# A change to a kernel

A Trainium2 kernel in Tile for eight cores. Each change is traced through the code before it is run; then its result is given, and at the end why.

## The inputs

From the reference program:

~~~python
kernel_name = 'mk_sandwich_d1_jaxref_r8_21cedd'
_drawn_inputs = setup_float32
def setup_float32(seed: int=0):
    np.random.seed(seed)
    _w = jnp.asarray
    def _L0_attn_setup():
        import jax, jax.numpy as jnp
        import numpy as np
        B, S, H_DIM = (2, 256, 256)
        N_HEADS, D_HEAD = (16, 128)
        key = jax.random.key(0)
        k1, k2, k3 = jax.random.split(key, 3)
        x = jax.random.normal(k1, (B, S, H_DIM), dtype=jnp.float32)
        w_qkv = jax.random.normal(k2, (H_DIM, 3 * N_HEADS * D_HEAD), dtype=jnp.float32) * 0.02
        w_o = jax.random.normal(k3, (N_HEADS * D_HEAD, H_DIM), dtype=jnp.float32) * 0.02
        return {'x': x, 'w_qkv': w_qkv, 'w_o': w_o}
    _L0_attn_in = _L0_attn_setup()
    def _L0_ffn_setup():
        import jax, jax.numpy as jnp
        import numpy as np
        EPS = 1e-08
        def _bit_quant(w):
            scale = jnp.maximum(jnp.mean(jnp.abs(w)), EPS)
            w_ternary = jnp.clip(jnp.round(w / scale), -1.0, 1.0)
            return w + jax.lax.stop_gradient(w_ternary - w)
        key = jax.random.key(0)
        k = jax.random.split(key, 5)
        emb, dff = (256, 1024)
        B, S = (4, 256)
        x = jax.random.normal(k[0], (B, S, emb), dtype=jnp.float32)
        w1 = jax.random.normal(k[1], (dff, emb), dtype=jnp.float32) * 0.02
        b1 = jax.random.normal(k[2], (dff,), dtype=jnp.float32) * 0.02
        w2 = jax.random.normal(k[3], (emb, dff), dtype=jnp.float32) * 0.02
        b2 = jax.random.normal(k[4], (emb,), dtype=jnp.float32) * 0.02
        return {'x': x, 'w1': w1, 'b1': b1, 'w2': w2, 'b2': b2}
    _L0_ffn_in = _L0_ffn_setup()
    _d = {'L0_attn_x': _L0_attn_in['x'], 'L0_attn_w_qkv': _L0_attn_in['w_qkv'], 'L0_attn_w_o': _L0_attn_in['w_o'], 'L0_ffn_w1': _L0_ffn_in['w1'], 'L0_ffn_b1': _L0_ffn_in['b1'], 'L0_ffn_w2': _L0_ffn_in['w2'], 'L0_ffn_b2': _L0_ffn_in['b2']}
    _x0 = _d['L0_attn_x']
    _d['L0_attn_x'] = jax.random.normal(jax.random.fold_in(jax.random.key(0), 1), (1, 2048, 256), dtype=_x0.dtype)
    del _x0
    return _d
def setup_float32(seed=0):
    import zlib
    import numpy as np
    out = dict(_drawn_inputs(seed))
    spreads = {}
    factors = {'L0_ffn_b1': 64.0, 'L0_ffn_b2': 64.0}
    for name, (base, spread) in spreads.items():
        noise = np.random.default_rng([zlib.crc32(name.encode()), seed]).standard_normal(out[name].shape)
        drawn = base * np.exp(spread * noise) if base else spread * noise
        out[name] = jnp.asarray(drawn.astype(out[name].dtype))
    for name, factor in factors.items():
        out[name] = (out[name] * factor).astype(out[name].dtype)
    return out
def setup_inputs():
    return {k: jnp.asarray(v).astype(jnp.bfloat16) for k, v in setup_float32(0).items()}
~~~

## The kernel

This version passes the check below.

~~~python
import concourse.bass as bass
import concourse.tile as tile
from concourse import mybir
from concourse.masks import make_identity
from concourse.kernels.custom_comms.mesh import (
    tile_mesh_allgather_device,
    tile_mesh_alltoall_device,
)
F32 = mybir.dt.float32
BF16 = mybir.dt.bfloat16
I32 = mybir.dt.int32
ACTF = mybir.ActivationFunctionType
ALU = mybir.AluOpType
AX = mybir.AxisListType
ET = mybir.EngineType
GROUPS = [list(range(8))]
EPS = 1e-5
MAGIC = 12582912.0
SC = 1.0 / float(128) ** 0.5
def input_shard_spec():
    return {"L0_attn_x": (None, ("core_a", "core_b", "hbm"), None)}
def kernel(tc, ins, outs):
    nc = tc.nc
    x, wqkv, wo = ins["L0_attn_x"], ins["L0_attn_w_qkv"], ins["L0_attn_w_o"]
    w1, b1, w2, b2 = (ins["L0_ffn_" + k] for k in ("w1", "b1", "w2", "b2"))
    x, wqkv, wo, w1, w2 = x[:, :, :], wqkv[:, :], wo[:, :], w1[:, :], w2[:, :]
    b1, b2 = b1[:], b2[:]
    out = outs[0][:, :, :]
    V, A, PE, G = nc.vector, nc.scalar, nc.tensor, nc.gpsimd
    with (
        tc.sbuf_pool(name="const", bufs=1) as cp,
        tc.sbuf_pool(name="ppool", bufs=7) as pp,
        tc.sbuf_pool(name="work", bufs=4) as wk,
        tc.psum_pool(name="ps", bufs=3) as ps,
        tc.psum_pool(name="psm", bufs=1) as psm,
        tc.manual_schedule(engines={ET.PE, ET.Activation, ET.DVE, ET.Pool, ET.SP}),
    ):
        def S(shape, dt, name):
            return cp.tile(shape, dt, name=name)
        pid = nc.sync.partition_id()
        xs = S([128, 2, 256], BF16, "xs")
        xv = x.flatten().rearrange("(p t h) -> p t h", p=128, t=2)
        nc.sync.dma_start(out=xs[:, 0, :], in_=xv[:, 0, :])
        nc.scalar.dma_start(out=xs[:, 1, :], in_=xv[:, 1, :])
        A.preload_act_table_set("natural_log_exp_and_others")
        wqk = S([128, 2, 2, 256], BF16, "wqk")
        wv4 = wqkv.rearrange("(kt p) (s f) -> p kt s f", p=128, s=3)
        for s in range(2):
            nc.sync.dma_start(out=wqk[:, :, s, :], in_=wv4[:, :, s, bass.ds(pid * 256, 256)])
        wv = [S([128, 2, 1024], BF16, f"wv{i}") for i in range(2)]
        nc.sync.dma_start(out=wv[0][:], in_=wv4[:, :, 2, 0:1024])
        wot = S([128, 16, 256], BF16, "wot")
        w1t = S([128, 8, 256], BF16, "w1t")
        w2t = S([128, 2, 1024], BF16, "w2t")
        b1t = S([1, 1024], BF16, "b1t")
        b2t = S([1, 256], BF16, "b2t")
        ident = S([128, 128], BF16, "ident")
        make_identity(nc, ident[:])
        epst = S([128, 1], F32, "epst")
        V.memset(epst[:], EPS)
        ones_row = S([1, 256], BF16, "ones_row")
        V.memset(ones_row[:], 1.0)
        ones_mat = S([128, 128], F32, "ones_mat")
        V.memset(ones_mat[:], 1.0 / (1024 * 256))
        def rstd(var, name):
            ln = wk.tile([128, 1], F32, name=name + "_ln")
            A.activation(ln[:], var, ACTF.Ln, bias=epst[:])
            rs = wk.tile([128, 1], F32, name=name + "_rs")
            A.activation(rs[:], ln[:], ACTF.Exp, scale=-0.5)
            return rs
        def stats(src, name):
            st = wk.tile([128, 6], F32, name=name + "_st")
            V.bn_stats(out=st[:], in_=src)
            mv = wk.tile([128, 2], F32, name=name + "_mv")
            V.bn_aggr(out=mv[:], in_=st[:])
            return mv
        xoT = S([128, 2, 2, 128], BF16, "xoT")
        xg = [S([128, 8, 2, 128], BF16, f"xg{j}") for j in range(2)]
        xn = S([128, 2, 256], BF16, "xn")
        mvs = [stats(xs[:, j, :], "l0") for j in range(2)]
        rss = [rstd(mvs[j][:, 1:2], "l0") for j in range(2)]
        mine = [S([128, 2, 128], BF16, f"mine{j}") for j in range(2)]
        for j in range(2):
            V.tensor_scalar(out=xn[:, j, :], in0=xs[:, j, :], scalar1=mvs[j][:, 0:1], scalar2=rss[j][:],
                            op0=ALU.subtract, op1=ALU.mult)
            tp = ps.tile([128, 2, 128], BF16, name="tp", tag="s")
            for kt in range(2):
                PE.transpose(tp[:, kt, :], xn[:, j, 128 * kt:128 * kt + 128], ident[:])
            V.tensor_copy(mine[j][:], tp[:])
            A.copy(xoT[:, :, j, :], tp[:])
            tile_mesh_allgather_device(tc, xg[j][:].rearrange("p r k f -> p r (k f)"),
                                       mine[j][:].rearrange("p k f -> p (k f)"),
                                       "R p f -> S p R f", replica_groups=GROUPS)
        qT = S([128, 2, 2048], BF16, "qT")
        kT = S([128, 2, 2048], BF16, "kT")
        def proj(s, h, c, eng, tag):
            dst = (qT, kT)[s]
            pool = ps if tag == "s" else psm
            pq = pool.tile([128, 512], F32, name="pq", tag=tag)
            for kt in range(2):
                PE.matmul(pq[:], lhsT=wqk[:, kt, s, 128 * h:128 * h + 128],
                          rhs=xg[c // 2][:, 4 * (c % 2):4 * (c % 2) + 4, kt, :], start=kt == 0, stop=kt == 1)
            d = dst[:, h, 512 * c:512 * c + 512]
            return lambda: (A.copy(d, pq[:]) if eng == "A" else V.tensor_copy(d, pq[:]))
        vT = S([128, 16, 256], BF16, "vT")
        def vwork(h, eng, tag):
            pool = ps if tag == "s" else psm
            pv = pool.tile([128, 2, 256], F32, name="pv", tag=tag)
            for i in range(2):
                w = wv[(h + i) // 8]
                o = 128 * ((h + i) % 8)
                for kt in range(2):
                    PE.matmul(pv[:, i, :], lhsT=w[:, kt, o:o + 128], rhs=xoT[:, kt, :, :],
                              start=kt == 0, stop=kt == 1)
            d = vT[:, h:h + 2, :]
            return lambda: (A.copy(d, pv[:]) if eng == "A" else V.tensor_copy(d, pv[:]))
        Y = S([128, 16, 2, 256], BF16, "Y")
        def ywork(h):
            py = psm.tile([128, 2, 256], F32, name="py", tag="m")
            for j in range(2):
                PE.matmul(py[:, j, :], lhsT=vT[:, h, 128 * j:128 * j + 128], rhs=wot[:, h, :], start=True, stop=True)
            return lambda: V.tensor_copy(Y[:, h, :, :], py[:])
        w1T = S([128, 2, 8, 128], BF16, "w1T")
        w2T = S([128, 8, 256], BF16, "w2T")
        w1q = S([128, 2048], BF16, "w1q")
        w2q = S([128, 2048], BF16, "w2q")
        def tern_scale(w, name):
            asum = S([128, 1], F32, name + "as")
            V.tensor_reduce(asum[:], w, AX.X, ALU.add, apply_absolute_value=True)
            pt = psm.tile([128, 1], F32, name="pt", tag="m")
            PE.matmul(pt[:], lhsT=ones_mat[:], rhs=asum[:], start=True, stop=True)
            sc_ = S([128, 1], F32, name + "sc")
            inv = S([128, 1], F32, name + "inv")
            nsc = S([128, 1], F32, name + "nsc")
            def fin():
                V.tensor_scalar(out=sc_[:], in0=pt[:], scalar1=1e-8, scalar2=None, op0=ALU.max)
                V.reciprocal(inv[:], sc_[:])
                V.tensor_scalar(out=nsc[:], in0=sc_[:], scalar1=-1.0, scalar2=None, op0=ALU.mult)
            return fin, sc_, inv, nsc
        def tern_quant(w, dst, sc_, inv, nsc):
            cl = wk.tile([128, 2048], F32, name="cl", bufs=1)
            G.tensor_scalar(out=cl[:], in0=w, scalar1=sc_[:], scalar2=nsc[:], op0=ALU.min, op1=ALU.max)
            G.tensor_scalar(out=cl[:], in0=cl[:], scalar1=inv[:], scalar2=MAGIC, op0=ALU.mult, op1=ALU.add)
            G.tensor_scalar(out=dst[:], in0=cl[:], scalar1=-MAGIC, scalar2=1.0, op0=ALU.add, op1=ALU.mult)
        def w1tr(kt):
            tp = psm.tile([128, 8, 128], BF16, name="tpw", tag="m")
            for ft in range(8):
                PE.transpose(tp[:, ft, :], w1q[:, ft * 256 + kt * 128:ft * 256 + kt * 128 + 128], ident[:])
            return lambda: V.tensor_copy(w1T[:, kt, :, :], tp[:])
        def w2tr(g):
            tp = psm.tile([128, 4, 2, 128], BF16, name="tpw2", tag="m")
            for i in range(4):
                for dt in range(2):
                    ft = 4 * g + i
                    PE.transpose(tp[:, i, dt, :], w2q[:, dt * 1024 + ft * 128:dt * 1024 + ft * 128 + 128], ident[:])
            return lambda: V.tensor_copy(w2T[:, 4 * g:4 * g + 4, :].rearrange("p i (dt d) -> p i dt d", dt=2), tp[:])
        for h in range(0, 8, 2):
            vwork(h, "A" if h % 4 else "V", "s")()
        proj(1, 0, 0, "V", "s")()
        proj(0, 0, 0, "A", "s")()
        proj(1, 0, 1, "V", "s")()
        G.tensor_copy(wv[1][0:1, 0, 0:1], xg[1][0:1, 0, 0, 0:1])
        nc.sync.dma_start(out=wv[1][:], in_=wv4[:, :, 2, 1024:2048])
        nc.sync.dma_start(out=wot[:], in_=wo.rearrange("(h d) n -> d h n", d=128))
        nc.sync.dma_start(out=w1t[:], in_=w1.rearrange("(t p) d -> p t d", p=128))
        nc.sync.dma_start(out=w2t[:], in_=w2.rearrange("(t p) f -> p t f", p=128))
        nc.sync.dma_start(out=b1t[:], in_=b1.unsqueeze(0))
        nc.sync.dma_start(out=b2t[:], in_=b2.unsqueeze(0))
        cacc = psm.tile([128, 32], F32, name="cacc", tag="cacc")
        csend = [S([128, 8, 2], F32, f"csend{h}") for h in range(2)]
        crecv = [S([128, 8, 2], F32, f"crecv{h}") for h in range(2)]
        sc_t, P_t, rz_t, zp_t = {}, {}, {}, {}
        state = {"first": True}
        def scores(s):
            i, half = divmod(s, 2)
            h, q = divmod(i, 16)
            sc = ps.tile([128, 1024], F32, name="sc", tag="s")
            for jj in range(2):
                o = 1024 * half + 512 * jj
                PE.matmul(sc[:, 512 * jj:512 * jj + 512], lhsT=qT[:, h, 128 * q:128 * q + 128],
                          rhs=kT[:, h, o:o + 512], start=True, stop=True)
            sc_t[s] = sc
        def on_act(i):
            return i < 2 or i % 16 >= 14 or i % 3 == 2
        def expo(s):
            i, half = divmod(s, 2)
            if half == 0:
                P_t[i] = pp.tile([128, 2048], BF16, name="P")
                if on_act(i):
                    zp_t[i] = wk.tile([128, 2], F32, name="zp", bufs=6)
            kw = dict(accum_out=zp_t[i][:, half:half + 1]) if on_act(i) else {}
            A.activation(P_t[i][:, 1024 * half:1024 * half + 1024], sc_t.pop(s)[:], ACTF.Exp, scale=SC, **kw)
        def zwork(i):
            z = wk.tile([128, 1], F32, name="z")
            if on_act(i):
                V.tensor_tensor(z[:], zp_t[i][:, 0:1], zp_t[i][:, 1:2], ALU.add)
            else:
                zs = wk.tile([128, 2048], BF16, name="zs", bufs=1)
                V.tensor_scalar(out=zs[:], in0=P_t[i][:], scalar1=1.0, scalar2=0.0, op0=ALU.mult, op1=ALU.add,
                                accum_out=z[:])
            rzb = wk.tile([128, 1], BF16, name="rzb", bufs=6)
            with nc.allow_low_precision("bf16 matmul operand"):
                V.reciprocal(rzb[:], z[:])
            rz_t[i] = rzb
        def colsum(i):
            h, q = divmod(i, 16)
            P, rzb = P_t.pop(i), rz_t.pop(i)
            for t in range(16):
                PE.matmul(cacc[:, 16 * h + t:16 * h + t + 1], lhsT=P[:, 128 * t:128 * t + 128],
                          rhs=rzb[:], start=state["first"], stop=q == 15, skip_group_check=True)
                state["first"] = False
        def send(h):
            V.tensor_copy(csend[h][:].rearrange("p r j -> p j r"), cacc[:, 16 * h:16 * h + 16].rearrange("p (j r) -> p j r", j=2))
            tile_mesh_alltoall_device(tc, crecv[h][:], csend[h][:], replica_groups=GROUPS)
        hold = {}
        def ts1():
            fin, *hold["w1"] = tern_scale(w1t[:].rearrange("p t d -> p (t d)"), "w1")
            return fin
        def ts2():
            tern_quant(w1t[:].rearrange("p t d -> p (t d)"), w1q, *hold["w1"])
            fin, *hold["w2"] = tern_scale(w2t[:].rearrange("p t f -> p (t f)"), "w2")
            return fin
        def tq2():
            tern_quant(w2t[:].rearrange("p t f -> p (t f)"), w2q, *hold["w2"])
            return lambda: None
        fill = []
        fill += [(4, lambda: proj(0, 0, 1, "V", "m"))]
        fill += [(4, lambda h=h: vwork(h, "V", "m")) for h in (8, 10)]
        fill += [(4, lambda: proj(0, 0, 2, "V", "m"))]
        fill += [(4, lambda h=h: vwork(h, "V", "m")) for h in (12, 14)]
        fill += [(4, lambda: proj(0, 0, 3, "V", "m"))]
        fill += [(4, lambda c=c: proj(1, 1, c, "V", "m")) for c in range(4)]
        fill += [(4, lambda: proj(0, 1, 0, "V", "m"))]
        fill += [(4, ts1), (4, ts2), (4, tq2)]
        fill += [(4, lambda h=h: ywork(h)) for h in range(0, 5)]
        fill += [(4, lambda c=c: proj(0, 1, c, "V", "m")) for c in (1, 2, 3)]
        fill += [(4, lambda h=h: ywork(h)) for h in range(5, 10)]
        fill += [(4, lambda kt=kt: w1tr(kt)) for kt in range(2)]
        fill += [(4, lambda g=g: w2tr(g)) for g in range(2)]
        fill += [(4, lambda h=h: ywork(h)) for h in range(10, 16)]
        po_h = {}
        def diagA(j):
            if j == 0:
                po_h["po"] = psm.tile([128, 2, 256], F32, name="po", tag="m")
            po = po_h["po"]
            for hh in range(8):
                dg = wk.tile([128, 128], BF16, name="dg", bufs=8)
                V.tensor_scalar(out=dg[:], in0=ident[:], scalar1=crecv[0][:, hh, j:j + 1], scalar2=None, op0=ALU.mult)
                PE.matmul(po[:, j, :], lhsT=dg[:], rhs=Y[:, 2 * hh, j, :], start=(hh == 0 and j == 0), stop=False,
                          skip_group_check=True)
            return lambda: None
        fill += [(56, lambda: diagA(0)), (58, lambda: diagA(1))]
        LAG = 3
        scores(0)
        proj(1, 0, 2, "V", "s")()
        proj(1, 0, 3, "A", "s")()
        scores(1)
        pend = None
        for s in range(64):
            i, half = divmod(s, 2)
            if s + 2 < 64:
                scores(s + 2)
            expo(s)
            if half == 0 and i >= LAG:
                colsum(i - LAG)
                if i - LAG == 15:
                    send(0)
            if pend is not None:
                pend()
                pend = None
            if half == 0 and i >= 1:
                zwork(i - 1)
            if fill and s >= fill[0][0]:
                if half == 1 or on_act(i - 1) or len(fill) > (64 - s) * 0.72:
                    pend = fill.pop(0)[1]()
        if pend is not None:
            pend()
        for f in fill:
            f[1]()()
        zwork(31)
        for i in range(32 - LAG, 32):
            colsum(i)
        send(1)
        po = po_h["po"]
        x1 = S([128, 2, 256], F32, "x1")
        x2 = S([128, 2, 256], BF16, "x2")
        ph = [ps.tile([128, 8, 128], F32, name=f"ph{j}", tag="s") for j in range(2)]
        for j in range(2):
            for ft in range(8):
                PE.matmul(ph[j][:, ft, :], lhsT=b1t[:, 128 * ft:128 * ft + 128], rhs=ones_row[:, 0:128],
                          start=ft % 4 == 0, stop=False, skip_group_check=True)
        for j in range(2):
            for hh in range(8):
                dg = wk.tile([128, 128], BF16, name="dg", bufs=8)
                c = crecv[1][:, hh, j:j + 1]
                if j == 0 or hh < 3:
                    V.tensor_scalar(out=dg[:], in0=ident[:], scalar1=c, scalar2=None, op0=ALU.mult)
                else:
                    A.activation(dg[:], ident[:], ACTF.Copy, scale=c)
                PE.matmul(po[:, j, :], lhsT=dg[:], rhs=Y[:, 2 * hh + 1, j, :], start=False, stop=hh == 7,
                          skip_group_check=True)
        nmr = [None, None]
        for j in range(2):
            mv = stats(po[:, j, :], "l1")
            rs = rstd(mv[:, 1:2], "l1")
            V.scalar_tensor_tensor(out=x1[:, j, :], in0=po[:, j, :], scalar=rs[:], in1=xs[:, j, :], op0=ALU.mult, op1=ALU.add)
            nmr[j] = wk.tile([128, 1], F32, name="nmr")
            V.tensor_tensor(nmr[j][:], mv[:, 0:1], rs[:], ALU.mult)
        x2T = [S([128, 2, 128], BF16, f"x2T{j}") for j in range(2)]
        for j in range(2):
            mv = stats(x1[:, j, :], "l2")
            rs = rstd(mv[:, 1:2], "l2")
            V.tensor_scalar(out=x2[:, j, :], in0=x1[:, j, :], scalar1=mv[:, 0:1], scalar2=rs[:],
                            op0=ALU.subtract, op1=ALU.mult)
            tp = psm.tile([128, 2, 128], BF16, name="tp2", tag="m")
            for kt in range(2):
                PE.transpose(tp[:, kt, :], x2[:, j, 128 * kt:128 * kt + 128], ident[:])
            V.tensor_copy(x2T[j][:], tp[:])
            G.tensor_scalar(out=x1[:, j, :], in0=x1[:, j, :], scalar1=nmr[j][:], scalar2=None, op0=ALU.subtract)
        A.preload_act_table_set("gelu_and_others")
        gT = [S([128, 8, 128], BF16, f"gT{j}") for j in range(2)]
        for j in range(2):
            for ft in range(8):
                for kt in range(2):
                    PE.matmul(ph[j][:, ft, :], lhsT=w1T[:, kt, ft, :], rhs=x2T[j][:, kt, :], start=False, stop=kt == 1,
                              skip_group_check=True)
            A.activation(gT[j][:], ph[j][:], ACTF.Gelu)
        A.preload_act_table_set("natural_log_exp_and_others")
        res = [S([128, 256], BF16, f"res{j}") for j in range(2)]
        every = [S([128, 8, 256], BF16, f"every{j}") for j in range(2)]
        ov = out.flatten().rearrange("(r p t h) -> t p r h", r=8, p=128, t=2)
        pf = psm.tile([128, 2, 256], F32, name="pf", tag="cacc")
        for j in range(2):
            PE.matmul(pf[:, j, :], lhsT=ones_row[:, 0:128], rhs=b2t[:], start=j == 0, stop=False, skip_group_check=True)
        for j in range(2):
            for ft in range(8):
                PE.matmul(pf[:, j, :], lhsT=gT[j][:, ft, :], rhs=w2T[:, ft, :], start=False, stop=ft == 7,
                          skip_group_check=True)
        for j in range(2):
            mv = stats(pf[:, j, :], "l3")
            rs = rstd(mv[:, 1:2], "l3")
            t = wk.tile([128, 256], F32, name="lt")
            V.tensor_scalar(out=t[:], in0=pf[:, j, :], scalar1=mv[:, 0:1], scalar2=rs[:],
                            op0=ALU.subtract, op1=ALU.mult)
            V.tensor_tensor(res[j][:], t[:], x1[:, j, :], ALU.add)
            tile_mesh_allgather_device(tc, every[j][:], res[j][:], "R p f -> S p R f", replica_groups=GROUPS)
            nc.sync.dma_start(out=ov[j], in_=every[j][:])
~~~

## The check

Each version is built for the chip and then run in the instruction-level simulator with its race detector on. The run must end, and the outputs must be finite and agree with the reference within bounds. A version can fail by a data race, a semaphore race, a deadlock, NaN or inf, wrong values, a read of memory that it has not written, or a refusal by the build. The simulator fills memory that was never written with NaN and refuses most reads of bytes that still belong to an earlier tile. Tile gives a tile its slot at its first write; tiles of one tag take their slots in the order in which the code first writes them, while other ready work may be reordered; a deadlock over slots is found when the kernel is built. The race detector takes semaphore waits and drains, with what follows from them, as order. Queue order serves between TensorE's matmuls and transposes, except in the row-tile case below; on another engine it does not order a compute instruction's write after an earlier compute instruction's read, whatever the distance. It also counts as data races, when nothing orders them, two engines on one PSUM bank and 32-partition quadrant, reads included; two matmuls from different row tiles of one tiling mode into one bank and quadrant; and two Pool instructions in which different Q7 cores both read or both write the same 16 partitions, the cores being counted from each operand's start partition. A wait on an engine's compute instruction covers its earlier compute instructions. Most reads of SBUF or PSUM bytes last written under another tensor's name are refused, padding included.

## Change 1, to the kernel above

~~~diff
--- before.py
+++ after.py
@@ -29,20 +29,22 @@
     V, A, PE, G = nc.vector, nc.scalar, nc.tensor, nc.gpsimd
     with (
         tc.sbuf_pool(name="const", bufs=1) as cp,
-        tc.sbuf_pool(name="ppool", bufs=7) as pp,
+        tc.sbuf_pool(name="ppool", bufs=8) as pp,
         tc.sbuf_pool(name="work", bufs=4) as wk,
         tc.psum_pool(name="ps", bufs=3) as ps,
-        tc.psum_pool(name="psm", bufs=1) as psm,
+        tc.psum_pool(name="psm", bufs=2) as psm,
         tc.manual_schedule(engines={ET.PE, ET.Activation, ET.DVE, ET.Pool, ET.SP}),
     ):
         def S(shape, dt, name):
             return cp.tile(shape, dt, name=name)
-        pid = nc.sync.partition_id()
         xs = S([128, 2, 256], BF16, "xs")
         xv = x.flatten().rearrange("(p t h) -> p t h", p=128, t=2)
         nc.sync.dma_start(out=xs[:, 0, :], in_=xv[:, 0, :])
         nc.scalar.dma_start(out=xs[:, 1, :], in_=xv[:, 1, :])
         A.preload_act_table_set("natural_log_exp_and_others")
+        pid = nc.sync.partition_id()
+        w1t = S([128, 8, 256], BF16, "w1t")
+        nc.sync.dma_start(out=w1t[:], in_=w1.rearrange("(t p) d -> p t d", p=128))
         wqk = S([128, 2, 2, 256], BF16, "wqk")
         wv4 = wqkv.rearrange("(kt p) (s f) -> p kt s f", p=128, s=3)
         for s in range(2):
@@ -50,7 +52,6 @@
         wv = [S([128, 2, 1024], BF16, f"wv{i}") for i in range(2)]
         nc.sync.dma_start(out=wv[0][:], in_=wv4[:, :, 2, 0:1024])
         wot = S([128, 16, 256], BF16, "wot")
-        w1t = S([128, 8, 256], BF16, "w1t")
         w2t = S([128, 2, 1024], BF16, "w2t")
         b1t = S([1, 1024], BF16, "b1t")
         b2t = S([1, 256], BF16, "b2t")
@@ -83,24 +84,26 @@
         for j in range(2):
             V.tensor_scalar(out=xn[:, j, :], in0=xs[:, j, :], scalar1=mvs[j][:, 0:1], scalar2=rss[j][:],
                             op0=ALU.subtract, op1=ALU.mult)
+        for j in range(2):
             tp = ps.tile([128, 2, 128], BF16, name="tp", tag="s")
             for kt in range(2):
                 PE.transpose(tp[:, kt, :], xn[:, j, 128 * kt:128 * kt + 128], ident[:])
             V.tensor_copy(mine[j][:], tp[:])
-            A.copy(xoT[:, :, j, :], tp[:])
             tile_mesh_allgather_device(tc, xg[j][:].rearrange("p r k f -> p r (k f)"),
                                        mine[j][:].rearrange("p k f -> p (k f)"),
-                                       "R p f -> S p R f", replica_groups=GROUPS)
+                                       "R p f -> S p R f", replica_groups=GROUPS, stream=f"xg{j}")
+            A.copy(xoT[:, :, j, :], tp[:])
         qT = S([128, 2, 2048], BF16, "qT")
         kT = S([128, 2, 2048], BF16, "kT")
-        def proj(s, h, c, eng, tag):
+        def proj(s, h, c, eng, tag, lo=0, hi=4):
             dst = (qT, kT)[s]
             pool = ps if tag == "s" else psm
-            pq = pool.tile([128, 512], F32, name="pq", tag=tag)
+            n = 128 * (hi - lo)
+            pq = pool.tile([128, n], F32, name="pq", tag=tag)
             for kt in range(2):
                 PE.matmul(pq[:], lhsT=wqk[:, kt, s, 128 * h:128 * h + 128],
-                          rhs=xg[c // 2][:, 4 * (c % 2):4 * (c % 2) + 4, kt, :], start=kt == 0, stop=kt == 1)
-            d = dst[:, h, 512 * c:512 * c + 512]
+                          rhs=xg[c // 2][:, 4 * (c % 2) + lo:4 * (c % 2) + hi, kt, :], start=kt == 0, stop=kt == 1)
+            d = dst[:, h, 512 * c + 128 * lo:512 * c + 128 * hi]
             return lambda: (A.copy(d, pq[:]) if eng == "A" else V.tensor_copy(d, pq[:]))
         vT = S([128, 16, 256], BF16, "vT")
         def vwork(h, eng, tag):
@@ -122,55 +125,58 @@
             return lambda: V.tensor_copy(Y[:, h, :, :], py[:])
         w1T = S([128, 2, 8, 128], BF16, "w1T")
         w2T = S([128, 8, 256], BF16, "w2T")
-        w1q = S([128, 2048], BF16, "w1q")
-        w2q = S([128, 2048], BF16, "w2q")
-        def tern_scale(w, name):
-            asum = S([128, 1], F32, name + "as")
-            V.tensor_reduce(asum[:], w, AX.X, ALU.add, apply_absolute_value=True)
-            pt = psm.tile([128, 1], F32, name="pt", tag="m")
-            PE.matmul(pt[:], lhsT=ones_mat[:], rhs=asum[:], start=True, stop=True)
-            sc_ = S([128, 1], F32, name + "sc")
-            inv = S([128, 1], F32, name + "inv")
-            nsc = S([128, 1], F32, name + "nsc")
-            def fin():
-                V.tensor_scalar(out=sc_[:], in0=pt[:], scalar1=1e-8, scalar2=None, op0=ALU.max)
-                V.reciprocal(inv[:], sc_[:])
-                V.tensor_scalar(out=nsc[:], in0=sc_[:], scalar1=-1.0, scalar2=None, op0=ALU.mult)
-            return fin, sc_, inv, nsc
-        def tern_quant(w, dst, sc_, inv, nsc):
-            cl = wk.tile([128, 2048], F32, name="cl", bufs=1)
-            G.tensor_scalar(out=cl[:], in0=w, scalar1=sc_[:], scalar2=nsc[:], op0=ALU.min, op1=ALU.max)
-            G.tensor_scalar(out=cl[:], in0=cl[:], scalar1=inv[:], scalar2=MAGIC, op0=ALU.mult, op1=ALU.add)
-            G.tensor_scalar(out=dst[:], in0=cl[:], scalar1=-MAGIC, scalar2=1.0, op0=ALU.add, op1=ALU.mult)
-        def w1tr(kt):
-            tp = psm.tile([128, 8, 128], BF16, name="tpw", tag="m")
+        w1r = S([128, 2, 8, 128], BF16, "w1r")
+        w2r = S([128, 8, 256], BF16, "w2r")
+        def w1tr(kt, eng, pool, tag):
+            tp = pool.tile([128, 8, 128], BF16, name="tpw", tag=tag)
             for ft in range(8):
-                PE.transpose(tp[:, ft, :], w1q[:, ft * 256 + kt * 128:ft * 256 + kt * 128 + 128], ident[:])
-            return lambda: V.tensor_copy(w1T[:, kt, :, :], tp[:])
+                PE.transpose(tp[:, ft, :], w1t[:, ft, kt * 128:kt * 128 + 128], ident[:])
+            return lambda: (A.copy(w1r[:, kt, :, :], tp[:]) if eng == "A" else V.tensor_copy(w1r[:, kt, :, :], tp[:]))
         def w2tr(g):
             tp = psm.tile([128, 4, 2, 128], BF16, name="tpw2", tag="m")
             for i in range(4):
                 for dt in range(2):
                     ft = 4 * g + i
-                    PE.transpose(tp[:, i, dt, :], w2q[:, dt * 1024 + ft * 128:dt * 1024 + ft * 128 + 128], ident[:])
-            return lambda: V.tensor_copy(w2T[:, 4 * g:4 * g + 4, :].rearrange("p i (dt d) -> p i dt d", dt=2), tp[:])
+                    PE.transpose(tp[:, i, dt, :], w2t[:, dt, ft * 128:ft * 128 + 128], ident[:])
+            return lambda: V.tensor_copy(w2r[:, 4 * g:4 * g + 4, :].rearrange("p i (dt d) -> p i dt d", dt=2), tp[:])
+        asum = [S([128, 2], F32, f"asum{i}") for i in range(2)]
+        def tern_sum(k, w, half):
+            V.tensor_reduce(asum[k][:, half:half + 1], w[:, 1024 * half:1024 * half + 1024], AX.X, ALU.add,
+                            apply_absolute_value=True)
+            return lambda: None
+        def tern_quant(k, w, dst):
+            pt = psm.tile([128, 1], F32, name="pt", tag="m")
+            for half in range(2):
+                PE.matmul(pt[:], lhsT=ones_mat[:], rhs=asum[k][:, half:half + 1], start=half == 0, stop=half == 1)
+            sc_ = S([128, 1], F32, f"tsc{k}")
+            inv = S([128, 1], F32, f"tinv{k}")
+            def fin():
+                V.tensor_scalar(out=sc_[:], in0=pt[:], scalar1=1e-8, scalar2=None, op0=ALU.max)
+                V.reciprocal(inv[:], sc_[:])
+                cl = wk.tile([128, 2048], F32, name="cl", bufs=1)
+                G.tensor_scalar(out=cl[:], in0=w, scalar1=inv[:], scalar2=MAGIC, op0=ALU.mult, op1=ALU.add)
+                G.tensor_scalar(out=cl[:], in0=cl[:], scalar1=-MAGIC, scalar2=1.0, op0=ALU.add, op1=ALU.mult)
+                G.tensor_scalar(out=dst, in0=cl[:], scalar1=1.0, scalar2=-1.0, op0=ALU.min, op1=ALU.max)
+            return fin
+        w1rv, w1qv = (t[:].rearrange("p k t f -> p (k t f)") for t in (w1r, w1T))
+        w2rv, w2qv = (t[:].rearrange("p t d -> p (t d)") for t in (w2r, w2T))
+        w1tr(0, "A", psm, "m")()
+        w1tr(1, "A", psm, "m")()
         for h in range(0, 8, 2):
             vwork(h, "A" if h % 4 else "V", "s")()
-        proj(1, 0, 0, "V", "s")()
-        proj(0, 0, 0, "A", "s")()
+        proj(0, 0, 0, "V", "s", 0, 1)()
+        proj(1, 0, 0, "A", "s")()
         proj(1, 0, 1, "V", "s")()
         G.tensor_copy(wv[1][0:1, 0, 0:1], xg[1][0:1, 0, 0, 0:1])
         nc.sync.dma_start(out=wv[1][:], in_=wv4[:, :, 2, 1024:2048])
         nc.sync.dma_start(out=wot[:], in_=wo.rearrange("(h d) n -> d h n", d=128))
-        nc.sync.dma_start(out=w1t[:], in_=w1.rearrange("(t p) d -> p t d", p=128))
         nc.sync.dma_start(out=w2t[:], in_=w2.rearrange("(t p) f -> p t f", p=128))
         nc.sync.dma_start(out=b1t[:], in_=b1.unsqueeze(0))
         nc.sync.dma_start(out=b2t[:], in_=b2.unsqueeze(0))
-        cacc = psm.tile([128, 32], F32, name="cacc", tag="cacc")
+        csum = [S([128, 16], F32, f"csum{h}") for h in range(2)]
         csend = [S([128, 8, 2], F32, f"csend{h}") for h in range(2)]
         crecv = [S([128, 8, 2], F32, f"crecv{h}") for h in range(2)]
         sc_t, P_t, rz_t, zp_t = {}, {}, {}, {}
-        state = {"first": True}
         def scores(s):
             i, half = divmod(s, 2)
             h, q = divmod(i, 16)
@@ -181,7 +187,7 @@
                           rhs=kT[:, h, o:o + 512], start=True, stop=True)
             sc_t[s] = sc
         def on_act(i):
-            return i < 2 or i % 16 >= 14 or i % 3 == 2
+            return i < 3 or i % 16 >= 14 or i % 3 == 2
         def expo(s):
             i, half = divmod(s, 2)
             if half == 0:
@@ -198,46 +204,45 @@
                 zs = wk.tile([128, 2048], BF16, name="zs", bufs=1)
                 V.tensor_scalar(out=zs[:], in0=P_t[i][:], scalar1=1.0, scalar2=0.0, op0=ALU.mult, op1=ALU.add,
                                 accum_out=z[:])
-            rzb = wk.tile([128, 1], BF16, name="rzb", bufs=6)
+            rzb = wk.tile([128, 1], BF16, name="rzb", bufs=8)
             with nc.allow_low_precision("bf16 matmul operand"):
                 V.reciprocal(rzb[:], z[:])
             rz_t[i] = rzb
-        def colsum(i):
+        def colsum(i, n):
             h, q = divmod(i, 16)
-            P, rzb = P_t.pop(i), rz_t.pop(i)
-            for t in range(16):
-                PE.matmul(cacc[:, 16 * h + t:16 * h + t + 1], lhsT=P[:, 128 * t:128 * t + 128],
-                          rhs=rzb[:], start=state["first"], stop=q == 15, skip_group_check=True)
-                state["first"] = False
-        def send(h):
-            V.tensor_copy(csend[h][:].rearrange("p r j -> p j r"), cacc[:, 16 * h:16 * h + 16].rearrange("p (j r) -> p j r", j=2))
-            tile_mesh_alltoall_device(tc, crecv[h][:], csend[h][:], replica_groups=GROUPS)
-        hold = {}
-        def ts1():
-            fin, *hold["w1"] = tern_scale(w1t[:].rearrange("p t d -> p (t d)"), "w1")
+            pc = psm.tile([128, 16], F32, name="pc", tag="m")
+            for k in range(n):
+                P, rzb = P_t.pop(i + k), rz_t.pop(i + k)
+                for t in range(16):
+                    PE.matmul(pc[:, t:t + 1], lhsT=P[:, 128 * t:128 * t + 128], rhs=rzb[:],
+                              start=k == 0 and t == 0, stop=k == n - 1, skip_group_check=True)
+            def fin():
+                if q == 0:
+                    V.tensor_copy(csum[h][:], pc[:])
+                elif q + n < 16:
+                    V.tensor_tensor(csum[h][:], pc[:], csum[h][:], ALU.add)
+                else:
+                    V.tensor_tensor(csend[h][:].rearrange("p r j -> p j r"), pc[:].rearrange("p (j r) -> p j r", j=2),
+                                    csum[h][:].rearrange("p (j r) -> p j r", j=2), ALU.add)
+                    tile_mesh_alltoall_device(tc, crecv[h][:], csend[h][:], replica_groups=GROUPS, stream=f"c{h}")
             return fin
-        def ts2():
-            tern_quant(w1t[:].rearrange("p t d -> p (t d)"), w1q, *hold["w1"])
-            fin, *hold["w2"] = tern_scale(w2t[:].rearrange("p t f -> p (t f)"), "w2")
-            return fin
-        def tq2():
-            tern_quant(w2t[:].rearrange("p t f -> p (t f)"), w2q, *hold["w2"])
-            return lambda: None
         fill = []
         fill += [(4, lambda: proj(0, 0, 1, "V", "m"))]
-        fill += [(4, lambda h=h: vwork(h, "V", "m")) for h in (8, 10)]
-        fill += [(4, lambda: proj(0, 0, 2, "V", "m"))]
-        fill += [(4, lambda h=h: vwork(h, "V", "m")) for h in (12, 14)]
-        fill += [(4, lambda: proj(0, 0, 3, "V", "m"))]
-        fill += [(4, lambda c=c: proj(1, 1, c, "V", "m")) for c in range(4)]
-        fill += [(4, lambda: proj(0, 1, 0, "V", "m"))]
-        fill += [(4, ts1), (4, ts2), (4, tq2)]
-        fill += [(4, lambda h=h: ywork(h)) for h in range(0, 5)]
-        fill += [(4, lambda c=c: proj(0, 1, c, "V", "m")) for c in (1, 2, 3)]
-        fill += [(4, lambda h=h: ywork(h)) for h in range(5, 10)]
-        fill += [(4, lambda kt=kt: w1tr(kt)) for kt in range(2)]
-        fill += [(4, lambda g=g: w2tr(g)) for g in range(2)]
-        fill += [(4, lambda h=h: ywork(h)) for h in range(10, 16)]
+        fill += [(99, lambda h=h: vwork(h, "V", "m")) for h in (8, 10)]
+        fill += [(12, lambda: proj(0, 0, 2, "V", "m"))]
+        fill += [(99, lambda h=h: vwork(h, "V", "m")) for h in (12, 14)]
+        fill += [(20, lambda: proj(0, 0, 3, "V", "m"))]
+        fill += [(28, lambda c=c: proj(1, 1, c, "V", "m")) for c in range(4)]
+        fill += [(28, lambda: proj(0, 1, 0, "V", "m"))]
+        fill += [(99, lambda: tern_sum(0, w1rv, 0)), (99, lambda: tern_sum(0, w1rv, 1))]
+        fill += [(99, lambda: tern_quant(0, w1rv, w1qv))]
+        fill += [(99, lambda g=g: w2tr(g)) for g in range(2)]
+        fill += [(36, lambda: proj(0, 1, 1, "V", "m"))]
+        fill += [(99, lambda h=h: ywork(h)) for h in range(0, 3)]
+        fill += [(44, lambda: proj(0, 1, 2, "V", "m")), (52, lambda: proj(0, 1, 3, "V", "m"))]
+        fill += [(99, lambda: tern_sum(1, w2rv, 0)), (99, lambda: tern_sum(1, w2rv, 1))]
+        fill += [(99, lambda: tern_quant(1, w2rv, w2qv))]
+        fill += [(99, lambda h=h: ywork(h)) for h in range(3, 16)]
         po_h = {}
         def diagA(j):
             if j == 0:
@@ -249,38 +254,43 @@
                 PE.matmul(po[:, j, :], lhsT=dg[:], rhs=Y[:, 2 * hh, j, :], start=(hh == 0 and j == 0), stop=False,
                           skip_group_check=True)
             return lambda: None
-        fill += [(56, lambda: diagA(0)), (58, lambda: diagA(1))]
-        LAG = 3
+        fill += [(99, lambda: diagA(0)), (99, lambda: diagA(1))]
         scores(0)
         proj(1, 0, 2, "V", "s")()
         proj(1, 0, 3, "A", "s")()
         scores(1)
-        pend = None
+        proj(0, 0, 0, "V", "s", 1, 4)()
+        pend = []
+        nfill = len(fill)
+        done = 0
+        zdone = 0
         for s in range(64):
             i, half = divmod(s, 2)
             if s + 2 < 64:
                 scores(s + 2)
             expo(s)
-            if half == 0 and i >= LAG:
-                colsum(i - LAG)
-                if i - LAG == 15:
-                    send(0)
-            if pend is not None:
-                pend()
-                pend = None
+            for f in pend:
+                f()
+            pend = []
             if half == 0 and i >= 1:
                 zwork(i - 1)
-            if fill and s >= fill[0][0]:
-                if half == 1 or on_act(i - 1) or len(fill) > (64 - s) * 0.72:
-                    pend = fill.pop(0)[1]()
-        if pend is not None:
-            pend()
+                zdone = i
+            if half == 1 and i - done >= 4:
+                pend.append(colsum(done, 2))
+                done += 2
+            want = (s - 1) * nfill / 61 - (nfill - len(fill))
+            while fill and (want > 0 or any(dl < s + 1 + k for k, (dl, _) in enumerate(fill))):
+                pend.append(fill.pop(0)[1]())
+                want -= 1
+        for f in pend:
+            f()
         for f in fill:
             f[1]()()
+        while done < 30:
+            colsum(done, 2)()
+            done += 2
         zwork(31)
-        for i in range(32 - LAG, 32):
-            colsum(i)
-        send(1)
+        colsum(30, 2)()
         po = po_h["po"]
         x1 = S([128, 2, 256], F32, "x1")
         x2 = S([128, 2, 256], BF16, "x2")
@@ -299,25 +309,26 @@
                     A.activation(dg[:], ident[:], ACTF.Copy, scale=c)
                 PE.matmul(po[:, j, :], lhsT=dg[:], rhs=Y[:, 2 * hh + 1, j, :], start=False, stop=hh == 7,
                           skip_group_check=True)
-        nmr = [None, None]
-        for j in range(2):
-            mv = stats(po[:, j, :], "l1")
-            rs = rstd(mv[:, 1:2], "l1")
-            V.scalar_tensor_tensor(out=x1[:, j, :], in0=po[:, j, :], scalar=rs[:], in1=xs[:, j, :], op0=ALU.mult, op1=ALU.add)
-            nmr[j] = wk.tile([128, 1], F32, name="nmr")
-            V.tensor_tensor(nmr[j][:], mv[:, 0:1], rs[:], ALU.mult)
         x2T = [S([128, 2, 128], BF16, f"x2T{j}") for j in range(2)]
-        for j in range(2):
-            mv = stats(x1[:, j, :], "l2")
-            rs = rstd(mv[:, 1:2], "l2")
-            V.tensor_scalar(out=x2[:, j, :], in0=x1[:, j, :], scalar1=mv[:, 0:1], scalar2=rs[:],
+        m1 = [stats(po[:, j, :], "l1") for j in range(2)]
+        r1 = [rstd(m1[j][:, 1:2], "l1") for j in range(2)]
+        m2, r2 = [None] * 2, [None] * 2
+        for j in range(2):
+            V.scalar_tensor_tensor(out=x1[:, j, :], in0=po[:, j, :], scalar=r1[j][:], in1=xs[:, j, :], op0=ALU.mult, op1=ALU.add)
+            m2[j] = stats(x1[:, j, :], "l2")
+            r2[j] = rstd(m2[j][:, 1:2], "l2")
+        A.preload_act_table_set("gelu_and_others")
+        for j in range(2):
+            V.tensor_scalar(out=x2[:, j, :], in0=x1[:, j, :], scalar1=m2[j][:, 0:1], scalar2=r2[j][:],
                             op0=ALU.subtract, op1=ALU.mult)
             tp = psm.tile([128, 2, 128], BF16, name="tp2", tag="m")
             for kt in range(2):
                 PE.transpose(tp[:, kt, :], x2[:, j, 128 * kt:128 * kt + 128], ident[:])
             V.tensor_copy(x2T[j][:], tp[:])
-            G.tensor_scalar(out=x1[:, j, :], in0=x1[:, j, :], scalar1=nmr[j][:], scalar2=None, op0=ALU.subtract)
-        A.preload_act_table_set("gelu_and_others")
+        for j in range(2):
+            nmr = wk.tile([128, 1], F32, name="nmr")
+            V.tensor_tensor(nmr[:], m1[j][:, 0:1], r1[j][:], ALU.mult)
+            V.tensor_scalar(out=x1[:, j, :], in0=x1[:, j, :], scalar1=nmr[:], scalar2=None, op0=ALU.subtract)
         gT = [S([128, 8, 128], BF16, f"gT{j}") for j in range(2)]
         for j in range(2):
             for ft in range(8):
@@ -329,19 +340,19 @@
         res = [S([128, 256], BF16, f"res{j}") for j in range(2)]
         every = [S([128, 8, 256], BF16, f"every{j}") for j in range(2)]
         ov = out.flatten().rearrange("(r p t h) -> t p r h", r=8, p=128, t=2)
-        pf = psm.tile([128, 2, 256], F32, name="pf", tag="cacc")
+        pf = psm.tile([128, 2, 256], F32, name="pf", tag="m")
         for j in range(2):
             PE.matmul(pf[:, j, :], lhsT=ones_row[:, 0:128], rhs=b2t[:], start=j == 0, stop=False, skip_group_check=True)
         for j in range(2):
             for ft in range(8):
                 PE.matmul(pf[:, j, :], lhsT=gT[j][:, ft, :], rhs=w2T[:, ft, :], start=False, stop=ft == 7,
                           skip_group_check=True)
-        for j in range(2):
-            mv = stats(pf[:, j, :], "l3")
-            rs = rstd(mv[:, 1:2], "l3")
+        m3 = [stats(pf[:, j, :], "l3") for j in range(2)]
+        r3 = [rstd(m3[j][:, 1:2], "l3") for j in range(2)]
+        for j in range(2):
             t = wk.tile([128, 256], F32, name="lt")
-            V.tensor_scalar(out=t[:], in0=pf[:, j, :], scalar1=mv[:, 0:1], scalar2=rs[:],
+            V.tensor_scalar(out=t[:], in0=pf[:, j, :], scalar1=m3[j][:, 0:1], scalar2=r3[j][:],
                             op0=ALU.subtract, op1=ALU.mult)
             V.tensor_tensor(res[j][:], t[:], x1[:, j, :], ALU.add)
-            tile_mesh_allgather_device(tc, every[j][:], res[j][:], "R p f -> S p R f", replica_groups=GROUPS)
+            tile_mesh_allgather_device(tc, every[j][:], res[j][:], "R p f -> S p R f", replica_groups=GROUPS, stream=f"o{j}")
             nc.sync.dma_start(out=ov[j], in_=every[j][:])
~~~

### Trace

**1. The diff, hunk by hunk.**
- Pools: `ppool` goes from 7 to 8 slots and `psm` from 1 to 2.
- `partition_id` moves below the x loads, and w1t is allocated and loaded earlier.
- Prologue: the normalisations are separated from the transposes, each `A.copy(xoT...)` follows its all-gather, and `stream=` names appear.
- `proj` takes `lo`/`hi`, a sub-range of the four 128-column blocks.
- Ternary path: raw weights are transposed into w1r/w2r, summed by halves, then quantised into w1T/w2T.
- `cacc` becomes a `pc` tile (tag "m") per two query tiles, summed into csum.
- `on_act`, the rzb depth, the fill list and the fill loop change; `pend` becomes a list.
- Tail: statistics are grouped, the gelu table load moves up, the x1 correction moves to VectorE, and `pf` moves to tag "m".

**2. PSUM space.** Tag "s" has three slots of `[128, 1024]` F32, 4 KiB or two banks each, so six banks. Tag "m" has at most 2 KiB per tile (`[128,2,256]` F32, `[128,8,128]` BF16), so two slots are two banks. No "cacc" tag remains, since `pf` uses "m". The sum is 8 of 8 banks, and it fits.

**3. SBUF.** One more P slot adds 4 KiB. w1q and w2q (8 KiB) leave while w1r and w2r (8 KiB) arrive. The rest is small, so a full sum is unnecessary.

**4. Prologue and projections.** scores(0) reads qT columns 0..127 and kT 0..1023. `proj(0,0,0,"V","s",0,1)` gives n=128 and writes `dst[:, 0, 0:128]`; `proj(1,0,0)` and `proj(1,0,1)` write the kT part. scores(1) follows `proj(1,0,2)` and `proj(1,0,3)`. scores(2) is issued at s=0, after `proj(0,0,0,"V","s",1,4)`, which writes 128..511 from `xg[0][:, 1:4, kt, :]`. Every byte has a writer first. For tag "s", sc0, sc1 and the last pq fill three slots; scores(2) waits for the copy of pq, which waits for nothing later. VectorE and ScalarE both read `tp`; the pair stays inside one tensor, and Tile serialises accesses to one bank by different engines.

**5. Fill schedule.** Do the projections arrive before their scores? Counting the list: 1+2+1+2+1+4+1+2+1+2+1+3+2+2+1+13+2 = 41. `want = (s-1)*41/61 - popped`.
- s=2: 0.67, pop `proj(0,0,1)`; s=3: 0.34, pop; s=4: 0.016, pop; s=5: negative; s=6: pop `proj(0,0,2)`.
- scores for i=4 are issued at s=6; the copy of `proj(0,0,1)` is emitted at s=3.
- `proj(0,0,3)` (index 6) pops at s=10 and is needed at s=22.
- `proj(1,1,3)` and `proj(0,1,0)` (10, 11) pop by s=18 and are needed at s=31 and s=30.
- `proj(0,1,1)` (17) pops at s=27, needed at 38; `proj(0,1,2)` (21) at s=33, needed at 46; `proj(0,1,3)` (22) at s=34, needed at 54.

The deadline term never fires first, so at most one fill is popped per trip.

**6. Two "m" slots and deferred readers.** Can three undrained tiles exist? A trip runs all of `pend` before making new tiles. New ones are at most one `pc` plus one fill tile, hence two. Their readers are emitted in the next trip and need no later "m" tile. The ternary sums allocate none.

**7. `po` holding one slot.** diagA(0) is index 39: at s=59 the product is 38.98, so it pops at s=60; diagA(1) pops at s=61. The last ywork popped at s=58 and drained at s=59. At s=59, i=29 and done=26, so no `pc` is open. From s=60 `po` owns one bank. At s=61, i=30, `colsum(26,2)` takes the other; its fin runs at s=62. `colsum(28,2)()` and `colsum(30,2)()` each drain at once. Could the second be handed the slot of `po`? Then `po` would wait on crecv[1], which waits on that pc: a cycle. Slots come from a free pool at first write, so the freed bank serves both. tp2 and `pf` follow, by which time `po` is released or the other slot is free.

**8. Column sums.** For each pc, `start=k == 0 and t == 0` clears the bits of its bank once. The Trainium skill's PSUM page says such a matmul clears the bank's bits and that later ones without it overwrite where the bit is clear. So t=1..15 overwrite at k=0 and accumulate at k=1. Nothing else is in that bank until release.
- done=0: q=0, copy to csum[0]. Trips i=6, 8, ... add.
- done=14 at i=18: q+n=16, the sum goes to csend[0] and the all-to-all starts at s=38.
- done=16 copies into csum[1]; done=30 sends csend[1].

diagA(0) at s=60 therefore reads a crecv[0] whose exchange was already emitted. The final add has one PSUM input (`pc`) and one SBUF input, which is legal. The j,r column mapping is as before.

**9. P and rzb lifetimes.** At i=6, half 1, P2..P6 are live: five of eight. rz for i-4 and i-3 exist, as zwork(i-1) ran at half 0. `on_act(2)` now gives both zp halves and their reader the same branch.

**10. Ternary arithmetic.** `w1t[:, ft, kt*128:...]` transposed is `w1r[d, kt, ft, f]`, the layout of w1T. `w2t[:, dt, ft*128:...]` goes to `w2r[:, ft, dt*128+d]`. Two 1024-wide halves cover each view; the two matmuls with 1/(1024·256) add them, giving the mean. Rounding w·inv and clipping to ±1 afterwards equals clipping first. GpSimd touches only SBUF: w1r/w2r, inv, cl and w1T/w2T. w1tr precedes tern_sum(0); w2tr pops at indices 15 and 16, is copied by the next trip, and its sums come at 23 and 24. w1T and w2T are written before the FFN reads them.

**11. Tail.** Each l1/l2/l3 tag has two tiles in four slots. ScalarE evaluates both r2 before the gelu load, runs Gelu, then reloads the ln/exp set before r3. `x1` is read by l2 statistics and by x2 before VectorE overwrites it; the same-engine write after read is tracked by Tile. nmr is m1·r1, the same value as before. `pf` keeps its single `start=j == 0`.

**12. Streams.** The body of the mesh helpers is not printed, so what `stream=` does is left open; the names xg0, xg1, c0, c1, o0, o1 are all distinct, and each call uses its own receive tile.

**13. Weighing.** No ordering, space or value fault followed from the printed lines. The riskiest new access is the pair of late `pc` tiles beside the long-lived `po`; it is closed by `colsum(done, 2)()` draining immediately and by free-pool slot allocation. The remaining doubt lies in the unseen `stream` argument. The forecast is a pass.

Verdict before the run: it passes the check (chance of passing: 82 in 100).

### Result

The version passed the check.

## Why change 1 passed

A near version read memory that it had not written, or went out of bounds:

~~~text
concourse.bass_interp.WorkerFailure: Worker process crashed during simulation: 1 (exit code 1), 2 (exit code 1), 3 (exit code 1), 4 (exit code 1), 8 (exit code 1)
Worker 1 raised RuntimeError: Attempt to read data for sbuf tensor qT_188 (id: 33) accessed memory that's uninitialized
(The other workers' errors are in this exception's `raised`, and on stderr.)
~~~

From that version to this one (the hunks that bear on the fault; one other is left out):

~~~diff
--- before.py
+++ after.py
@@ -228,19 +228,20 @@
             return fin
         fill = []
-        fill += [(2, lambda: proj(0, 0, 0, "V", "m", 1, 4))]
         fill += [(4, lambda: proj(0, 0, 1, "V", "m"))]
-        fill += [(4, lambda h=h: vwork(h, "V", "m")) for h in (8, 10)]
-        fill += [(4, lambda: proj(0, 0, 2, "V", "m"))]
-        fill += [(4, lambda h=h: vwork(h, "V", "m")) for h in (12, 14)]
-        fill += [(4, lambda: proj(0, 0, 3, "V", "m"))]
-        fill += [(4, lambda c=c: proj(1, 1, c, "V", "m")) for c in range(4)]
-        fill += [(4, lambda: proj(0, 1, 0, "V", "m"))]
-        fill += [(4, lambda: tern_sum(0, w1rv, 0)), (4, lambda: tern_sum(0, w1rv, 1)), (4, lambda: tern_quant(0, w1rv, w1qv))]
-        fill += [(4, lambda g=g: w2tr(g)) for g in range(2)]
-        fill += [(4, lambda h=h: ywork(h)) for h in range(0, 3)]
-        fill += [(4, lambda c=c: proj(0, 1, c, "V", "m")) for c in (1, 2, 3)]
-        fill += [(4, lambda h=h: ywork(h)) for h in range(3, 10)]
-        fill += [(4, lambda: tern_sum(1, w2rv, 0)), (4, lambda: tern_sum(1, w2rv, 1)), (4, lambda: tern_quant(1, w2rv, w2qv))]
-        fill += [(4, lambda h=h: ywork(h)) for h in range(10, 16)]
+        fill += [(99, lambda h=h: vwork(h, "V", "m")) for h in (8, 10)]
+        fill += [(12, lambda: proj(0, 0, 2, "V", "m"))]
+        fill += [(99, lambda h=h: vwork(h, "V", "m")) for h in (12, 14)]
+        fill += [(20, lambda: proj(0, 0, 3, "V", "m"))]
+        fill += [(28, lambda c=c: proj(1, 1, c, "V", "m")) for c in range(4)]
+        fill += [(28, lambda: proj(0, 1, 0, "V", "m"))]
+        fill += [(99, lambda: tern_sum(0, w1rv, 0)), (99, lambda: tern_sum(0, w1rv, 1))]
+        fill += [(99, lambda: tern_quant(0, w1rv, w1qv))]
+        fill += [(99, lambda g=g: w2tr(g)) for g in range(2)]
+        fill += [(36, lambda: proj(0, 1, 1, "V", "m"))]
+        fill += [(99, lambda h=h: ywork(h)) for h in range(0, 3)]
+        fill += [(44, lambda: proj(0, 1, 2, "V", "m")), (52, lambda: proj(0, 1, 3, "V", "m"))]
+        fill += [(99, lambda: tern_sum(1, w2rv, 0)), (99, lambda: tern_sum(1, w2rv, 1))]
+        fill += [(99, lambda: tern_quant(1, w2rv, w2qv))]
+        fill += [(99, lambda h=h: ywork(h)) for h in range(3, 16)]
         po_h = {}
         def diagA(j):
@@ -254,10 +255,12 @@
                           skip_group_check=True)
             return lambda: None
-        fill += [(56, lambda: diagA(0)), (58, lambda: diagA(1))]
+        fill += [(99, lambda: diagA(0)), (99, lambda: diagA(1))]
         scores(0)
         proj(1, 0, 2, "V", "s")()
         proj(1, 0, 3, "A", "s")()
         scores(1)
+        proj(0, 0, 0, "V", "s", 1, 4)()
         pend = []
+        nfill = len(fill)
         done = 0
         zdone = 0
~~~

The weak point is the split of `proj(0, 0, 0, ...)`. The call with `0, 1` writes only qT columns 0..127 of head 0. In trip s=0 the first work the loop issues is `scores(s + 2)`, that is `scores(2)`, with h=0, i=1 and q=1, which reads qT columns 128..255. The line that keeps this right is `proj(0, 0, 0, "V", "s", 1, 4)()`, run before the loop: it writes columns 128..511 and so covers q=1 to 3.

In the near version that work was the fill entry `(2, lambda: proj(0, 0, 0, "V", "m", 1, 4))`. In the loop as printed, before and after the change, every fill is consumed after `scores(s + 2)` within a trip, so nothing in the list could precede the read at s=0. The message names `qT_188` as uninitialized and prints no columns; by the code the first ones read unwritten are 128..255 of head 0.

The deciding rule is the stated check: a matmul's read of never-written SBUF is refused, and a write emitted later in program order cannot serve it. Before the change, one call wrote all 512 columns ahead of `scores(0)`.

The later projections are emitted in time: `proj(0, 0, 1)` pops at s=2 and is copied at s=3, while i=4 is scored at s=6.

The trace in hindsight. The forecast was right. Step 4 decided it, finding that `scores(2)` is issued at s=0 after the `1, 4` projection; step 5 covers the remaining projections, and its 41 entries and pop trips recount correctly.

Step 9 is false in "`on_act(2)` now gives": `on_act(2)` was already true, because 2 % 3 == 2, so `i < 3` alters nothing.

Step 7 relied on Tile's free-pool slots beside `po`, and step 12 left `stream=` open because the helpers' bodies are not printed. The pass settles both for this build and simulator run. Nothing was run on a chip. Step 13 named the late `pc` tiles beside `po` as riskiest; the near run shows that the first qT columns were the nearer risk.

To carry over. When a projection is split and part of it is deferred into a list drained inside a loop, compare the trip that emits the deferred write with the trip that issues the prefetched read (`scores(s + 2)`), including which comes first within a trip.
